# A change to a kernel

A Trainium2 kernel in raw Bass. Each change is traced through the code before it is run; then its result is given, and at the end why.

## The inputs

From the reference program:

~~~python
kernel_name = 'mk_flamingo_gated_d4_seqx_r8_96be85'
~~~

The reference program's inputs, by name, type and shape:

~~~text
x: float32 [4, 256, 256]
ctx_1024: float32 [4, 256, 128]
g_xattn: float32 [4]
g_ffn: float32 [4]
L0_xattn_Wq: float32 [128, 128]
L0_xattn_bq: float32 [128]
L0_xattn_Wk: float32 [128, 128]
L0_xattn_bk: float32 [128]
L0_ffn_gate_w: float32 [64, 256]
L0_ffn_w_gate: float32 [64, 256, 128]
L0_ffn_w_up: float32 [64, 256, 128]
L0_ffn_w_down: float32 [64, 128, 256]
L1_xattn_in_proj_w: float32 [256, 128]
L1_xattn_conv_w: float32 [256, 4]
L1_xattn_conv_b: float32 [256]
L1_xattn_x_proj_w: float32 [40, 256]
L1_xattn_dt_proj_w: float32 [256, 8]
L1_xattn_dt_proj_b: float32 [256]
L1_xattn_A_log: float32 [256, 16]
L1_xattn_D: float32 [256]
L1_ffn_A: float32 [64, 16, 256]
L1_ffn_B: float32 [64, 256, 16]
L1_ffn_W: float32 [256, 256]
L1_ffn_bias: float32 [256]
L2_xattn_Wq: float32 [256, 2048]
L2_xattn_Wk: float32 [128, 2048]
L2_xattn_Wv: float32 [128, 2048]
L2_xattn_Wo: float32 [2048, 256]
L2_xattn_gq: float32 [128]
L2_xattn_gk: float32 [128]
L2_ffn_Wr: float32 [8, 256]
L2_ffn_Wg: float32 [8, 176, 256]
L2_ffn_Wu: float32 [8, 176, 256]
L2_ffn_Wd: float32 [8, 256, 176]
L2_ffn_Wsg: float32 [352, 256]
L2_ffn_Wsu: float32 [352, 256]
L2_ffn_Wsd: float32 [256, 352]
L3_xattn_in_proj_w: float32 [256, 128]
L3_xattn_conv_w: float32 [256, 1, 4]
L3_xattn_conv_b: float32 [256]
L3_xattn_x_proj_w: float32 [40, 256]
L3_xattn_dt_proj_w: float32 [256, 8]
L3_xattn_dt_proj_b: float32 [256]
L3_xattn_A_log: float32 [256, 16]
L3_xattn_D: float32 [256]
L3_ffn_gate_w: float32 [32, 256]
L3_ffn_Wg: float32 [32, 256, 96]
L3_ffn_Wu: float32 [32, 256, 96]
L3_ffn_Wd: float32 [32, 96, 256]
L3_ffn_cWg: float32 [16, 256, 128]
L3_ffn_cWu: float32 [16, 256, 128]
L3_ffn_cWd: float32 [16, 128, 256]
~~~

## The kernel

This version passes the check below. Parts that the changes do not touch are left out, as marked.

~~~python
from contextlib import ExitStack
import concourse.bass as bass
from concourse import mybir
F32 = mybir.dt.float32
BF16 = mybir.dt.bfloat16
I32 = mybir.dt.int32
U32 = mybir.dt.uint32
ALU = mybir.AluOpType
ACT = mybir.ActivationFunctionType
AX_X = mybir.AxisListType.X
ds = bass.ds
P = 128
B, S, D = 4, 256, 256
C = 128
T = B * S
NT = T // P
HD = D // P
TPB = S // P
HALF = 512
# ... lines 20 to 23 left out
ARENA = 32768
class Link:
    def __init__(self, eng, sem):
        self.eng, self.sem, self.base, self.i, self.per, self.n = eng, sem, 0, None, 0, 0
# ... lines 28 to 33 left out
    def __call__(self, ins):
        ins.then_inc(self.sem, 1)
        if self.i is None:
            self.base += 1
            self.eng.wait_ge(self.sem, self.base)
        else:
            self.n += 1
            self.eng.wait_ge(self.sem, self.i * self.per + (self.base + self.n))
def flamingo_kernel(nc, A, out):
    with ExitStack() as ctx:
        def sb(name, shape, dt=F32):
            return ctx.enter_context(nc.sbuf_tensor(name, shape, dt))
        def sem(name):
            return ctx.enter_context(nc.semaphore(name))
        ctx.enter_context(nc.allow_non_contiguous_dma(reason="small parameters, loaded once"))
        bank = [ctx.enter_context(nc.psum_tensor(f"bank{i}", [P, HALF], F32)) for i in range(8)]
# ... lines 50 to 61 left out
        arena = sb("arena", [P, ARENA])
        def area(at, *shape):
            n = 1
            for k in shape:
                n *= k
            assert at + n <= ARENA, (at, n)
            v = arena[:, at:at + n]
            if len(shape) == 2:
                v = v.rearrange("p (a b) -> p a b", a=shape[0])
            elif len(shape) == 3:
                v = v.rearrange("p (a b c) -> p a b c", a=shape[0], b=shape[1])
            return v
# ... lines 74 to 114 left out
        def prep_pe(pe, first, last_group):
            if first == 0:
                pe.wait_ge(s_const, 2)
            for n in range(first, last_group):
                blocks, dst = prep_groups[n]
# ... lines 120 to 134 left out
        def prep_act(act, first, last_group):
            for n in range(first, last_group):
                blocks, dst = prep_groups[n]
                act.wait_ge(s_prep_t, n + 1)
                nc.scalar.copy(dst, bank[n % 2][0:dst.shape[0], 0:dst.shape[1]]).then_inc(s_prep, 1)
        def gate_act(act):
            act.wait_ge(s_ld_g, 32)
            nc.scalar.activation(tanh_g[:, :, :], gates[:, :, :], ACT.Tanh).then_inc(s_gate, 1)
# ... lines 143 to 193 left out
        at = SSM_AT
# ... lines 195 to 204 left out
        at = ssm_tmp
# ... lines 206 to 253 left out
        def ssm_loads_sp(sp):
            for m, name in enumerate(SSM):
# ... lines 256 to 265 left out
                for dst, src in loads:
                    sp.dma_start(dst, src).then_inc(s_ld_ssm, 16)
# ... lines 268 to 274 left out
        def ssm_in_pe(pe, m):
            if m:
                pe.wait_ge(s_ssm_y, B * HC)
                pe.wait_ge(s_f0_ye, PAIRS)
# ... lines 279 to 318 left out
        def ssm_dt_pe(pe, m):
# ... lines 320 to 326 left out
            for c in range(HC):
                for h in range(2):
                    nc.tensor.matmul(ssm_bank(2 * c + h)[:, :], dtT[:, HC * m + c, :],
                                     x_dbl[0:DR, h * HALF:(h + 1) * HALF], start=True, stop=True).then_inc(s_sp_dtp, 1)
        def ssm_dt_act(act, m):
            for h in range(2):
# ... lines 333 to 335 left out
                nc.scalar.copy(x_dbl[:, h * HALF:(h + 1) * HALF], ssm_bank(h)[0:DR + 2 * DS, :]).then_inc(s_sp_dbl, 1)
# ... lines 337 to 370 left out
        def ssm_load_sp(sp, m, b, g):
# ... lines 372 to 378 left out
            for k, (dst, sems) in enumerate(((ssm_B, s_ssm_B), (ssm_C, s_ssm_C))):
                src = bc_rows[m][ds(b, 1), k * DS + g * NB:k * DS + (g + 1) * NB, :].rearrange("a n l -> a (n l)")
                sp.dma_start(dst[:, g % 2, :], src.to_broadcast([P, NB * S])).then_inc(sems[g % 2], 16)
# ... lines 382 to 420 left out
        def ssm_hC(eng, ops, m, b, j):
# ... lines 422 to 424 left out
            eng.wait_ge(s_ssm_h, q + 1)
            eng.wait_ge(s_ssm_C[g % 2], turns * 16 + 16)
            if not (isinstance(b, int) and b == 0 and j < 2):
                eng.wait_ge((s_ssm_sum, s_ssm_red)[m], b * GB * HC + (j - 1))
# ... lines 429 to 559 left out
        def l0x_act(act):
            for w in range(2):
                for h in range(2):
                    act.wait_ge(s_l0_qkp, 2 * w + h + 1)
                    dst = (att_q, att_k)[w][:, h * HALF:(h + 1) * HALF]
                    nc.scalar.activation(dst, bank[2 + 2 * w + h][:, :], ACT.Identity,
# ... lines 566 to 583 left out
        def l0x_act_turn(act, b):
# ... lines 585 to 587 left out
            nc.scalar.copy(att_T[:, b % 2, :, :].rearrange("p a b -> p (a b)"), bank[4 + b % 2][:, :]).then_inc(s_l0_attT, 1)
# ... lines 589 to 617 left out
            norm_stats(dve, range(TPB * b, TPB * (b + 1)), s_l0_x, b + 1)
        E0, K0, CAP, F0 = 64, 8, 128, 128
# ... lines 620 to 626 stand in the diff
        f0_left = area(at, NT, E0); at += NT * E0
        f0_eq = area(at, K0, E0); at += K0 * E0
        F0_W = at
        assert F0_W == F0_W_AT
        f0_wg = area(at, RING, 2, D); at += RING * 2 * D
# ... lines 632 to 648 stand in the diff
        iota_e = sb("iota_e", [P, E0])
        iota_c = sb("iota_c", [P, CAP])
        token_1 = sb("token_1", [P, NT])
        slots = sb("slots", [P, E0], I32)
        f0_top = sb("f0_top", [P, NT])
        f0_sum = sb("f0_sum", [P, NT])
        f0_w = sb("f0_w", [P, NT, K0])
        slot_w = sb("slot_w", [P, E0])
        put = sb("put", [P, E0], I32)
        slot_none = sb("slot_none", [P, E0])
        none_row = sb("none_row", [P, 1])
        f0_i = sb("f0_i", [P, NT, K0], U32)
        f0_if = sb("f0_if", [P, NT, K0])
        f0_pos = sb("f0_pos", [P, NT, K0])
# ... lines 663 to 677 left out
        s_f0_xgT = sem("s_f0_xgT")
        s_f0_gu = sem("s_f0_gu")
        s_f0_sg = sem("s_f0_sg")
        s_f0_h = sem("s_f0_h")
# ... lines 682 to 690 stand in the diff
        f0_groups, n_groups = [], 0
        for n in range(PAIRS):
# ... lines 693 to 696 left out
        def f0_const_pool(pool):
            nc.gpsimd.memset(f0_zero, 0.0).then_inc(s_f0_zero, 1)
            nc.gpsimd.iota(none_row[:, :], [[1, 1]], base=T + 1, channel_multiplier=1, allow_small_or_imprecise_dtypes=True)
# ... lines 700 to 703 left out
            nc.gpsimd.iota(iota_e[:, :], [[1, E0]], base=0, channel_multiplier=0, allow_small_or_imprecise_dtypes=True)
            nc.gpsimd.iota(iota_c[:, :], [[1, CAP]], base=0, channel_multiplier=0, allow_small_or_imprecise_dtypes=True)
            nc.gpsimd.iota(token_1[:, :], [[P, NT]], base=1, channel_multiplier=1,
                           allow_small_or_imprecise_dtypes=True).then_inc(s_f0_const, 1)
        def f0_weights_sp(sp):
            def load(n, r):
                for m, (dst, name) in enumerate(((f0_wg, "L0_ffn_w_gate"), (f0_wu, "L0_ffn_w_up"), (f0_wd, "L0_ffn_w_down"))):
# ... lines 711 to 714 left out
                    sp.dma_start(dst[:, r, :, :], src[:, ds(2 * n, 2), :]).then_inc(s_f0_w[r], 16)
            return load
# ... lines 717 to 723 stand in the diff
            sp.wait_ge(s_l0_out, B)
            for n in range(RING):
                load(n, n)
            sp.wait_ge(s_l0_x, B)
# ... lines 728 to 738 stand in the diff
                for b, j in f0_groups[n]:
# ... lines 740 to 750 stand in the diff
            pool.wait_ge(s_f0_slots, 1)
            pool.wait_ge(s_f0_yrows, 16)
            def gather(n):
                if n >= RING:
                    pool.wait_ge(s_f0_T, n - RING + 1)
                for e in range(2):
                    nc.gpsimd.indirect_dma_start(
                        out=f0_xg[:, n % RING, e, :], out_offset=None, in_=y_rows,
                        in_offset=bass.IndirectOffsetOnAxis(ap=slots[:, 2 * n + e:2 * n + e + 1], axis=0),
# ... lines 760 to 774 stand in the diff
                    gather(n)
                if n >= LATE:
                    scatter(n - LATE)
        def f0_pe(pe):
            norm_pe(pe, 1, 1)
            pe.wait_ge(s_yT, NT)
            for i in range(NT):
                for h in range(HD):
                    last = nc.tensor.matmul(bank[2][:, i * E0:(i + 1) * E0], yT[:, h, i * P:(i + 1) * P], gwT[:, h, :],
# ... lines 784 to 788 left out
            for i in range(NT):
                for j in range(i + 1):
                    last = nc.tensor.matmul(bank[3][:, i * E0:(i + 1) * E0], tri[:, :] if j == i else ones_b[:, :],
                                            f0_mask[:, j, :], start=(j == 0), stop=(j == i))
            last.then_inc(s_f0_rank, 1)
            for i in range(NT):
                pe.wait_ge(s_f0_rhs, i + 1)
                pe.wait_ge(s_f0_oc, i + 1)
                for k in range(K0):
                    last = nc.tensor.matmul(bank[2][:, 0:2 * E0], r_oc[:, i % 2, k, :], r_rhs[:, i % 2, k, :],
                                            start=(i == 0 and k == 0), stop=(i == NT - 1 and k == K0 - 1))
                last.then_inc(s_f0_place, 1)
            def turn(n, r, m, tn):
                pe.wait_ge(s_f0_xg[r], tn * 32 + 32)
                if not (isinstance(n, int) and n < 2):
                    pe.wait_ge(s_f0_xgT, n - 1)
# ... lines 805 to 809 left out
            def gate_up(n, r, m, tn):
                pe.wait_ge(s_f0_xgT, n + 1)
                pe.wait_ge(s_f0_w[r], tn * 48 + 48)
                if not (isinstance(n, int) and n < 2):
                    pe.wait_ge(s_f0_h, n - 1)
                for w, wt in enumerate((f0_wg, f0_wu)):
                    for e in range(2):
# ... lines 817 to 823 stand in the diff
                pe.wait_ge(s_f0_h, n + 1)
# ... lines 825 to 831 stand in the diff
                return n, n % RING, n % 2, n // RING
            pe.wait_ge(s_sp_e, 4)
            turn(*args(0))
            pe.wait_ge(s_f0_slots, 2)
            for n in range(PAIRS):
                if n + 1 < PAIRS:
# ... lines 838 to 843 left out
            down(*args(PAIRS - 1))
            for b, j in f0_groups[PAIRS - 1]:
                ssm_pe(pe, 0, b, j)
        def f0_act_eng(act):
            norm_act(act, 1)
            act.wait_ge(s_f0_top, 1)
            for i in range(NT):
                last = nc.scalar.activation(f0_prob[:, i, :], bank[2][:, i * E0:(i + 1) * E0], ACT.Exp,
# ... lines 852 to 854 left out
            for i in range(NT):
# ... lines 856 to 858 left out
                nc.scalar.activation(r_rhs[:, i % 2, :, 0:E0], r_eq[:, i % 2, :, :], ACT.Copy, scale=token_1[:, i:i + 1])
                for k in range(K0):
                    last = nc.scalar.activation(r_rhs[:, i % 2, k, E0:2 * E0], r_eq[:, i % 2, k, :], ACT.Copy,
                                                scale=f0_w[:, i, k:k + 1])
# ... lines 863 to 886 stand in the diff
                    step(n + 1, (n + 1) % RING, (n + 1) % 2)
                silu(n, n % RING, n % 2)
# ... lines 889 to 892 left out
            n = PAIRS - 1
            evict(n, n % RING, n % 2)
        def f0_dve(dve):
# ... lines 896 to 902 left out
            dve_link(nc.vector.tensor_tensor(f0_prob[:, :, :], f0_prob[:, :, :],
                                             f0_sum[:, :].unsqueeze(2).to_broadcast([P, NT, E0]), ALU.mult))
# ... lines 905 to 912 left out
                                    ALU.not_equal).then_inc(s_f0_mask, 1)
            dve_link(nc.vector.tensor_copy(f0_if[:, :, :], f0_i[:, :, :]))
# ... lines 915 to 920 stand in the diff
                nc.vector.tensor_tensor(r_eq[:, i % 2, :, :], iota_e[:, :].unsqueeze(1).to_broadcast([P, K0, E0]),
                                        f0_if[:, i, :].unsqueeze(2).to_broadcast([P, K0, E0]),
                                        ALU.is_equal).then_inc(s_f0_eq, 1)
                dve.wait_ge(s_f0_eq, i + 1)
                dve_link(nc.vector.tensor_tensor(
                    prod, r_eq[:, i % 2, :, :], bank[3][:, i * E0:(i + 1) * E0].unsqueeze(1).to_broadcast([P, K0, E0]),
# ... lines 927 to 930 left out
                nc.vector.tensor_tensor(r_oc[:, i % 2, :, :], iota_c[:, :].unsqueeze(1).to_broadcast([P, K0, CAP]),
                                        f0_pos[:, i, :].unsqueeze(2).to_broadcast([P, K0, CAP]),
                                        ALU.is_equal).then_inc(s_f0_oc, 1)
            dve.wait_ge(s_f0_place, NT)
            dve_link(nc.vector.tensor_scalar(slots[:, :], bank[2][:, 0:E0], 1.0, 0.0, ALU.subtract, ALU.max))
            dve.sem_inc(s_f0_slots, 1)
            dve.wait_ge(s_f0_const, 1)
            dve_link(nc.vector.tensor_scalar(slot_none[:, :], bank[2][:, 0:E0], 0.0, none_row[:, 0:1], ALU.is_equal, ALU.mult))
            nc.vector.scalar_tensor_tensor(out=put[:, :], in0=bank[2][:, 0:E0], scalar=-1.0, in1=slot_none[:, :],
                                           op0=ALU.add, op1=ALU.add)
            dve_link(nc.vector.tensor_scalar(slot_w[:, :], bank[2][:, E0:2 * E0], tanh_g[:, 1, 0:1], None, ALU.mult))
# ... lines 942 to 955 stand in the diff
                    ssm_dt_dve(dve, 0, n, 0)
                elif n < 2 * HC:
# ... lines 958 to 960 left out
                    ssm_dve(dve, 0, b, j)
            ssm_sum_dve(dve, 0, B - 1)
# ... lines 963 to 972 stand in the diff
        CH = AR // P
        l1_back_end = F0_W + 24 * D
# ... lines 975 to 984 stand in the diff
        l1_free = F0_W + NT * S
        l1_PT = area(l1_free, 2, AR)
        l1_eq = area(l1_free + 2 * AR, K1 * A1)
        assert l1_free + 2 * AR + K1 * A1 <= l1_back_end
# ... lines 989 to 993 left out
        l1_v = sb("l1_v", [P, 2, R1])
        l1_bias = sb("l1_bias", [1, D])
        ones_row = sb("ones_row", [1, P])
        ones_col = sb("ones_col", [P, 1])
        s_l1_ld = sem("s_l1_ld")
        s_l1_pt = sem("s_l1_pt")
        s_l1_prep = sem("s_l1_prep")
# ... lines 1001 to 1005 left out
        s_l1_Pt = sem("s_l1_Pt")
        s_l1_PT = sem("s_l1_PT")
# ... lines 1008 to 1027 stand in the diff
                    (loaded, base), count = loads[n]
                    pe.wait_ge(loaded, base + count)
                if n >= 2:
# ... lines 1031 to 1036 left out
                last.then_inc(written[0], 1)
        def turn_act(act, groups, banks, written, copied):
            for n, (blocks, dst) in enumerate(groups):
# ... lines 1040 to 1046 stand in the diff
        def l1_pe(pe):
            norm_pe(pe, 3, 2)
            pe.wait_ge(s_yT, 3 * NT // 2)
            pe.wait_ge(s_l1_prep, len(l1_groups))
            pe.wait_ge(s_sp_e, 8)
            pe.wait_ge(s_ones, 1)
            def vectors(i):
                if i >= 2:
                    pe.wait_ge(s_l1_mv, i - 1)
                for q in range(2):
                    for h in range(HD):
                        last = nc.tensor.matmul(bank[2 + 2 * (i % 2) + q][:, :], yT[:, h, i * P:(i + 1) * P],
                                                l1_AT[:, h, q * HALF:(q + 1) * HALF], start=(h == 0), stop=(h == HD - 1))
                last.then_inc(s_l1_vec, 1)
            vectors(0)
            for i in range(NT):
                if i + 1 < NT:
                    vectors(i + 1)
                dst = bank[i % 2][:, 0:D]
                if i >= 2:
                    pe.wait_ge(s_l1_x, i - 1)
                for h in range(HD):
                    nc.tensor.matmul(dst, yT[:, h, i * P:(i + 1) * P], l1_WT[:, h, :], start=(h == 0), stop=False)
                nc.tensor.matmul(dst, ones_row[0:1, :], l1_bias[0:1, :], start=False, stop=False)
# ... lines 1071 to 1073 left out
                for c in range(CH):
# ... lines 1075 to 1078 left out
                for c in range(CH):
                    last = nc.tensor.matmul(dst, l1_PT[:, i % 2, c * P:(c + 1) * P], l1_BT[:, c, :],
                                            start=False, stop=(c == CH - 1))
                last.then_inc(s_l1_out, 1)
        def l1_act(act):
            norm_act(act, 2)
            def squares(i):
# ... lines 1086 to 1088 left out
                for q in range(2):
                    last = nc.scalar.activation(l1_sq[:, q * HALF:(q + 1) * HALF], bank[2 + 2 * (i % 2) + q][:, :], ACT.Square)
                last.then_inc(s_l1_sq, 1)
            squares(0)
            for i in range(NT):
# ... lines 1094 to 1098 left out
                for q in range(2):
                    last = nc.scalar.copy(l1_PT[:, i % 2, q * HALF:(q + 1) * HALF], bank[6 + q][:, :])
                last.then_inc(s_l1_PT, 1)
        def l1_dve(dve):
# ... lines 1103 to 1105 left out
            def choose(i):
                dve.wait_ge(s_l1_sq, i + 1)
                dve_link(V.tensor_reduce(l1_arrow[:, :], l1_sq.rearrange("p (a r) -> p a r", r=R1), AX_X, ALU.add))
# ... lines 1109 to 1117 left out
                for q in range(2):
                    half = A1 // 2
                    last = V.tensor_tensor(l1_mv[:, q * HALF:(q + 1) * HALF].rearrange("p (a r) -> p a r", r=R1),
                                           bank[2 + 2 * (i % 2) + q][:, :].rearrange("p (a r) -> p a r", r=R1),
                                           l1_mask[:, i % 2, q * half:(q + 1) * half].unsqueeze(2).to_broadcast([P, half, R1]),
# ... lines 1123 to 1125 left out
                dve_link(V.tensor_reduce(l1_v[:, i % 2, :], l1_mv.rearrange("p (a r) -> p r a", r=R1), AX_X, ALU.add))
# ... lines 1127 to 1139 left out
        def l1_pool(pool):
            nc.gpsimd.memset(ones_col[:, :], 1.0)
            nc.gpsimd.memset(ones_row[:, :], 1.0).then_inc(s_ones, 1)
            for i in range(NT):
# ... lines 1144 to 1146 left out
                if i < 2:
                    pool.wait_ge(s_l1_prep, len(l1_groups))
                nc.gpsimd.tensor_tensor(l1_P[:, i % 2, :].rearrange("p (a r) -> p a r", r=R1),
                                        l1_mask[:, i % 2, :].unsqueeze(2).to_broadcast([P, A1, R1]),
                                        l1_v[:, i % 2, :].unsqueeze(1).to_broadcast([P, A1, R1]),
# ... lines 1152 to 1154 left out
        at = l1_free + 2 * AR + K1 * A1
# ... lines 1156 to 1158 left out
        x_kT = area(at, 2, T); at += 2 * T
        x_qT = area(at, 2, T); at += 2 * T
        x_qsq = area(at, T); at += T
        x_P = area(at, 2, TPB * S); at += 2 * TPB * S
        x_PT = area(at, 2, TPB * S); at += 2 * TPB * S
        x_OT = area(at, 2, T); at += 2 * T
# ... lines 1165 to 1167 left out
        assert 2 * NT * 2 * P + NT * P <= l1_free + 2 * AR + K1 * A1
# ... lines 1169 to 1186 left out
        def after(eng, sem_, value):
            if not (isinstance(value, int) and value <= 0):
                eng.wait_ge(sem_, value)
        def x_sp(sp):
# ... lines 1191 to 1196 stand in the diff
                sp.dma_start(x_wkv[:, r, 0:P], A["L2_xattn_Wk"][:, ds(h * P, P)]).then_inc(s_x_w[r], 16)
                sp.dma_start(x_wkv[:, r, P:2 * P], A["L2_xattn_Wv"][:, ds(h * P, P)]).then_inc(s_x_w[r], 16)
# ... lines 1199 to 1203 left out
            def head(i, k):
                h = i * HB + k
                if not (isinstance(h, int) and h >= H - 2):
# ... lines 1207 to 1209 left out
                if k % 2 == 0 and not (isinstance(h, int) and h < 2):
# ... lines 1211 to 1222 left out
        def x_pe(pe):
# ... lines 1224 to 1235 left out
            def q(h, r, n, turns):
# ... lines 1237 to 1239 left out
                for c in range(HD):
                    last = nc.tensor.matmul(bank[2 + n][:, :], x_wq[:, r, c * P:(c + 1) * P],
                                            yT[:, c, n * HALF:(n + 1) * HALF], start=(c == 0), stop=(c == HD - 1))
# ... lines 1243 to 1343 left out
        def x_act(act):
# ... lines 1345 to 1357 left out
            def qcopy(h, r, n):
                act.wait_ge(s_x_q, 2 * h + n + 1)
                after(act, s_x_S, 4 * h - 4)
                nc.scalar.copy(x_qT[:, r, n * HALF:(n + 1) * HALF], bank[2 + n][:, :]).then_inc(s_x_qc, 1)
# ... lines 1362 to 1385 left out
            def ptcopy(s, par):
                act.wait_ge(s_x_Pt, s + 1)
                after(act, s_x_O, s - 1)
                nc.scalar.copy(x_PT[:, par, :], bank[6][:, :]).then_inc(s_x_PTc, 1)
# ... lines 1390 to 1542 left out
        at = 0
# ... lines 1544 to 1546 left out
        g_wbc = area(at, RC, T); at += RC * T
# ... lines 1548 to 1552 left out
        g_sg = area(g_raw, 2, HALF)
        g_m = area(g_raw + 2 * HALF, HALF)
        g_hT = area(g_raw + 3 * HALF, 4, HALF)
# ... lines 1556 to 1566 left out
        g_w = sb("g_w", [P, NT, E2])
        g_wT = ssm_y[0:E2, 0, :, :, :].rearrange(
            "p b c l -> p (b c l)")[:, 0:T]
# ... lines 1570 to 1576 stand in the diff
        s_g_top = (s_l1_sq, NT)
        s_g_exp = (s_l1_mv, NT)
        s_g_w = (s_l1_v, NT)
# ... lines 1580 to 1593 left out
        for raw, dst in ((g_raw_g, g_gT), (g_raw_u, g_uT)):
            for c in range(0, GC, 2):
                cols = sum(HD * g_rows[k] for k in (c, c + 1))
                g_groups.append(([raw[0:g_rows[k], k, h * P:(h + 1) * P] for k in (c, c + 1) for h in range(HD)],
                                 dst[:, c * D:c * D + cols]))
# ... lines 1599 to 1609 left out
        def g_sp(sp):
            sp.wait_ge(s_ssm_red_y, GROUPS)
            pad = FS2 // P * P
            sp.dma_start(g_wr[:, :], A["L2_ffn_Wr"]).then_inc(s_g_ld[0], 16)
            sp.dma_start(e_gw[:, :], A["L3_ffn_gate_w"]).then_inc(s_g_ld[0], 16)
            for dst, name, shared, loaded in ((g_raw_g, "Wg", "Wsg", s_g_ldg), (g_raw_u, "Wu", "Wsu", s_g_ldu)):
                sp.dma_start(dst[:, 0:RC, :], A["L2_ffn_" + name].rearrange("e f d -> (e f) d").rearrange(
                    "(c p) d -> p c d", p=P)).then_inc(loaded[0], 16)
                sp.dma_start(dst[:, RC:GC - 1, :], A["L2_ffn_" + shared][0:pad, :].rearrange("(c p) d -> p c d", p=P)
                             ).then_inc(loaded[0], 16)
                sp.dma_start(dst[0:FS2 - pad, GC - 1, :], A["L2_ffn_" + shared][pad:FS2, :]).then_inc(loaded[0], 16)
# ... lines 1621 to 1627 left out
            for c, p0, p1, e in g_spans:
                sp.dma_start(g_wbc[p0:p1, c, :], w_rows[e:e + 1, :].to_broadcast([p1 - p0, T])
                             ).then_inc((s_g_bc0 if c < FEW else s_g_bc)[0], 16)
        g_steps = [(n, c) for n in range(2) for c in list(range(RC, GC)) + list(range(RC))]
        def g_pe(pe):
            turn_pe(pe, g_groups, (4, 5), s_g_pt, s_g_prep,
                    {0: (s_g_ld, 16 * 2), 2: (s_g_ldg, 16 * 3), 2 + GC // 2: (s_g_ldu, 16 * 3), 2 + GC: (s_g_ldd, 16 * 3)})
# ... lines 1635 to 1675 left out
        def g_act(act):
# ... lines 1677 to 1684 left out
            for t in range(2 * GC):
                if t == 1:
                    wait(act, s_g_wt, 1)
                    for q in range(2):
                        nc.scalar.copy(g_wT[:, q * HALF:(q + 1) * HALF], bank[6 + q][0:E2, :]).then_inc(s_g_wT[0], 1)
# ... lines 1690 to 1694 left out
        def g_dve(dve):
# ... lines 1696 to 1724 left out
            for t in range(2 * GC):
# ... lines 1726 to 1735 left out
                else:
# ... lines 1737 to 1742 left out
                    V.tensor_tensor(h, g_m, g_wbc[:, c, n * HALF:(n + 1) * HALF], ALU.mult).then_inc(s_g_h[0], 1)
# ... lines 1744 to 1748 left out
        TILES = T * K3 // P + E3
        assert TILES == E0 and F3S == P
        at = 0
        e_w = arena[:, at:at + E3 * HD * 2 * F3].rearrange(
            "p (e h n) -> p e h n", e=E3, h=HD); at += E3 * HD * 2 * F3
        e_cw = arena[:, at:at + E3S * HD * 2 * F3S].rearrange("p (e h n) -> p e h n", e=E3S, h=HD); at += E3S * HD * 2 * F3S
# ... lines 1755 to 1788 left out
        s_e_tab = sem("s_e_tab")
        s_e_pad = sem("s_e_pad")
# ... lines 1791 to 1797 stand in the diff
        e_oc = scan_y[:, 0:2 * K3 * P].rearrange("p (r k c) -> p r k c", r=2, k=K3)
        e_ot = scan_y[:, 4 * D:4 * D + 2 * K3 * E0].rearrange("p (r k t) -> p r k t", r=2, k=K3)
        e_rhs = scan_y[:, 6 * D:6 * D + 4 * K3 * E0].rearrange("p (r k t) -> p r k t", r=2, k=K3)
        s_e_xg = [(s, 2 * 16 * PAIRS // RING) for s in s_f0_xg] + [(sem(f"s_e_xg{r}"), 0) for r in range(4, XR)]
# ... lines 1802 to 1810 stand in the diff
            wait(sp, s_g_x, 4)
            for dst, n, name in ((e_w, F3, "W"), (e_cw, F3S, "cW")):
                for w, kind in enumerate("gu"):
                    src = A["L3_ffn_" + name + kind].rearrange("e (h p) i -> p h e i", p=P)
                    for h in range(HD):
                        sp.dma_start(dst[:, :, h, w * n:(w + 1) * n], src[:, h, :, :]).then_inc(s_e_ld[0], 16)
# ... lines 1817 to 1819 left out
            sp.dma_start(e_sums[0][0:T, :].rearrange("(i p) d -> p i d", p=P), x[:, :, :]).then_inc(s_e_init[0], 16)
            sp.wait_ge(s_y, 8 * NT)
            sp.dma_start(y_rows.rearrange("(i p) d -> p i d", p=P), y[:, :, :]).then_inc(s_e_yrows[0], 16)
            for r in range(4):
                wait(sp, s_e_st[r], 16 * TILES // 4)
            for b in range(B):
                tiles = slice(TPB * b, TPB * (b + 1))
                for dst, rows in ((x, e_sums[0]), (e_more, e_sums[1])):
                    sp.dma_start(dst[:, tiles, :], rows[0:T, :].rearrange("(i p) d -> p i d", p=P)[:, tiles, :]
                                 ).then_inc(s_e_more[b][0], 16)
        def e_pool(pool):
# ... lines 1831 to 1833 left out
            def scatter(t):
                wait(pool, s_e_ye, t + 1)
                if t >= 2:
                    wait(pool, s_e_st[(t - 2) % 4], 16 * ((t - 2) // 4 + 1))
                if t == 0:
                    wait(pool, s_e_init, 16)
                nc.gpsimd.indirect_dma_start(
                    out=e_sums[t % 2], out_offset=bass.IndirectOffsetOnAxis(ap=put[:, t:t + 1], axis=0),
                    in_=e_ye[:, t % 4, :], in_offset=None, bounds_check=T + CAP - 1,
                    oob_is_err=True, compute_op=ALU.add).then_inc(s_e_st[t % 4][0], 16)
            LATE = XR + 3
            for t in range(TILES + LATE):
                if t < TILES:
                    if t >= XR:
                        wait(pool, s_e_T, t - XR + 1)
                    nc.gpsimd.indirect_dma_start(
                        out=e_xg[:, t % XR, :], out_offset=None, in_=y_rows,
                        in_offset=bass.IndirectOffsetOnAxis(ap=slots[:, t:t + 1], axis=0),
                        bounds_check=T - 1, oob_is_err=True).then_inc(s_e_xg[t % XR][0], 16)
# ... lines 1853 to 1877 left out
        def e_steps(eng, step):
# ... lines 1879 to 1951 left out
        def e_act(act):
# ... lines 1953 to 1969 left out
            def xgT_copy(t, r):
# ... lines 1971 to 1973 left out
                nc.scalar.copy(e_xgT[:, r, :], bank[r % 2][:, 0:2 * P]).then_inc(s_e_xgT[0], 1)
# ... lines 1975 to 1979 left out
            def hT_copy(t, r):
# ... lines 1981 to 1983 left out
                nc.scalar.copy(e_hT[:, r % 2, :], bank[4 + r % 2][:, 0:2 * P]).then_inc(s_e_hTc[0], 1)
# ... lines 1985 to 1993 left out
        def e_dve(dve):
# ... lines 1995 to 2060 left out
            V.scalar_tensor_tensor(out=put[:, :], in0=bank[5][:, 0:TILES], scalar=-1.0, in1=slot_none[:, :],
# ... lines 2062 to 2078 left out
            def evict(t, r, turns):
                wait(dve, s_e_d, t + 1)
                if not (static(t) and t < 4):
                    wait(dve, s_e_st[r], turns * 16)
# ... lines 2083 to 2089 left out
            for b in range(B):
                wait(dve, s_e_more[b], 32)
                rows = x[:, TPB * b:TPB * (b + 1), :].rearrange("p a n -> p (a n)")
                more = e_more[:, TPB * b:TPB * (b + 1), :].rearrange("p a n -> p (a n)")
                V.tensor_tensor(rows, rows, more, ALU.add).then_inc(s_e_x[0], 1)
# ... lines 2095 to 2101 left out
        dve_link, pool_link, act_link = Link(nc.vector, s_dve), Link(nc.gpsimd, s_pool), Link(nc.scalar, s_act)
        block = ctx.enter_context(nc.Block())
        @block.sync
# ... lines 2105 to 2111 stand in the diff
            e_sp(sp)
            store_sp(sp)
        @block.gpsimd
# ... lines 2115 to 2129 left out
        def _(act):
            prep_act(act, 0, 4)
            gate_act(act)
# ... lines 2133 to 2141 stand in the diff
            g_act(act)
            gated_act(act, 1, 6)
# ... lines 2144 to 2155 left out
        def _(pe):
            prep_pe(pe, 0, 4)
# ... lines 2158 to 2165 stand in the diff
            g_pe(pe)
            gated_pe(pe, 1)
            e_pe(pe)
_OUTS = [((B, S, D), 'float32')]
def kernel(**inputs):
# ... lines 2171 to 2176 left out
    for name in inputs:
        a = _np.ascontiguousarray(inputs[name])
        arrays[f"in_{name}_dram"] = a
        args[name] = nc.dram_tensor(f"in_{name}_dram", a.shape, _mybir.dt.from_np(a.dtype), kind="ExternalInput").ap()
    outs = []
    for i, (shape, dtype) in enumerate(_OUTS):
        dt = _mybir.dt.from_np(_np.dtype(dtype))
        outs.append(nc.dram_tensor(f"out_{i}_dram", shape, dt, kind="ExternalOutput").ap())
# ... lines 2185 to 2187 left out
~~~

## The check

Each version is built for the chip and then run in the instruction-level simulator with its race detector on. The run must end, and the outputs must be finite and agree with the reference within bounds. A version can fail by a data race, a semaphore race, a deadlock, NaN or inf, wrong values, a read of memory that it has not written, or a refusal by the build. The simulator fills memory that was never written with NaN and refuses most reads of bytes that still belong to an earlier tile. The race detector takes semaphore waits and drains, with what follows from them, as order. Queue order serves between TensorE's matmuls and transposes, except in the row-tile case below; on another engine it does not order a compute instruction's write after an earlier compute instruction's read, whatever the distance. It also counts as data races, when nothing orders them, two engines on one PSUM bank and 32-partition quadrant, reads included; two matmuls from different row tiles of one tiling mode into one bank and quadrant; and two Pool instructions in which different Q7 cores both read or both write the same 16 partitions, the cores being counted from each operand's start partition. A wait on an engine's compute instruction covers its earlier compute instructions. Most reads of SBUF or PSUM bytes last written under another tensor's name are refused, padding included.

## Change 1, to the kernel above

~~~diff
--- before.py
+++ after.py
@@ -620,7 +620,8 @@
         PAIRS = E0 // 2
         RING, TURN = 4, 8
         y_rows = nc.dram_tensor("y_rows", [T, D], F32, kind="Internal").ap()
-        f0_sums = [nc.dram_tensor(f"f0_sums{e}", [T + CAP, D], F32, kind="Internal").ap() for e in range(2)]
+        SUMS = 3
+        f0_sums = [nc.dram_tensor(f"f0_sums{e}", [T + CAP, D], F32, kind="Internal").ap() for e in range(SUMS)]
         e_sums = [nc.dram_tensor(f"e_sums{e}", [T + CAP, D], F32, kind="Internal").ap() for e in range(2)]
         at = 0
         f0_prob = area(at, NT, E0); at += NT * E0
@@ -632,17 +633,18 @@
         f0_wu = area(at, RING, 2, D); at += RING * 2 * D
         f0_wd = area(at, RING, 2, D); at += RING * 2 * D
         f0_xg = area(at, RING, 2, D); at += RING * 2 * D
-        f0_xgT = area(at, RING, 2 * D); at += RING * 2 * D
-        f0_sg = area(at, RING, 2 * P); at += RING * 2 * P
-        f0_hT = area(at, RING, 2 * P); at += RING * 2 * P
+        f0_xgT = area(at, 2, 2 * D); at += 2 * 2 * D
+        f0_sg = area(at, 2, 2 * P); at += 2 * 2 * P
+        f0_hT = area(at, 2, 2 * P); at += 2 * 2 * P
         f0_act = area(at, 2 * P); at += 2 * P
         f0_ye = area(at, RING, 2 * D); at += RING * 2 * D
         F0_END = at
-        f0_more = area(F0_W, NT, D)
+        f0_more = area(F0_W, SUMS - 1, NT * D)
         f0_zero = f0_ye.rearrange("p r (i d) -> p (r i) d", d=D)
-        r_oc = f0_xgT.rearrange("p r n -> p (r n)").rearrange("p (r k c) -> p r k c", r=2, k=K0)
         r_rhs = f0_xg.rearrange("p r e d -> p (r e d)").rearrange("p (r k n) -> p r k n", r=2, k=K0)
-        r_eq = f0_hT.rearrange("p r n -> p (r n)").rearrange("p (r k e) -> p r k e", r=2, k=K0)
+        r_at = F0_W + 4 * RING * 2 * D
+        r_oc = arena[:, r_at:r_at + 2 * K0 * CAP].rearrange("p (r k c) -> p r k c", r=2, k=K0)
+        r_eq = arena[:, r_at + 2 * K0 * CAP:r_at + 2 * K0 * (CAP + E0)].rearrange("p (r k e) -> p r k e", r=2, k=K0)
         f0_mask = sb("f0_mask", [P, NT, E0], BF16)
         tri = sb("tri", [P, P], BF16)
         ones_b = sb("ones_b", [P, P], BF16)
@@ -682,9 +684,12 @@
         s_f0_act = sem("s_f0_act")
         s_f0_d = sem("s_f0_d")
         s_f0_ye = sem("s_f0_ye")
-        s_f0_st = [sem(f"s_f0_st{r}") for r in range(RING)]
+        s_f0_sum = [sem(f"s_f0_sum{a}") for a in range(SUMS)]
+        def f0_added(eng, m):
+            eng.wait_ge(s_f0_sum[m % SUMS], 16 * (m // SUMS + 1))
         s_f0_zero = sem("s_f0_zero")
         s_f0_init = sem("s_f0_init")
+        INITS = 9
         s_f0_more = [sem(f"s_f0_more{b}") for b in range(B)]
         s_f0_x = sem("s_f0_x")
         START = 3
@@ -717,7 +722,7 @@
         def f0_sp(sp):
             load = f0_weights_sp(sp)
             sp.wait_ge(s_f0_zero, 1)
-            for rows in (f0_sums[1], e_sums[1]):
+            for rows in f0_sums[1:] + e_sums[1:]:
                 sp.dma_start(rows[0:T, :].rearrange("(i p) d -> p i d", p=P), f0_zero).then_inc(s_f0_init, 16)
             for rows in f0_sums + e_sums:
                 sp.dma_start(rows[T:T + CAP, :], f0_zero[:, 0, :]).then_inc(s_f0_init, 16)
@@ -728,11 +733,22 @@
             sp.dma_start(f0_sums[0][0:T, :].rearrange("(i p) d -> p i d", p=P), x[:, :, :]).then_inc(s_f0_init, 16)
             sp.wait_ge(s_y, 2 * NT)
             sp.dma_start(y_rows.rearrange("(i p) d -> p i d", p=P), y[:, :, :]).then_inc(s_f0_yrows, 16)
+            for h in range(HD):
+                sp.dma_start(l1_Brows.rearrange("p h (a r) -> p h a r", r=R1)[:, h, :, :],
+                             A["L1_ffn_B"].rearrange("a (h p) r -> p h a r", p=P)[:, h, :, :]).then_inc(s_l1_ld, 16)
+            sp.dma_start(l1_bias[:, :], A["L1_ffn_bias"].rearrange("(a n) -> a n", a=1)).then_inc(s_l1_ld, 16)
             ssm_bc_sp(sp, 0)
             for n in range(PAIRS):
                 if n + RING < PAIRS:
                     sp.wait_ge(s_f0_d, n + 1)
                     load(n + RING, n % RING)
+                if n == 10:
+                    A_rows = A["L1_ffn_A"].rearrange("a r h -> (a r) h").rearrange("(c p) h -> p c h", p=P)
+                    sp.dma_start(l1_Arows[0], A_rows[:, 0:6, :]).then_inc(s_l1_ld, 16)
+                    sp.dma_start(l1_Arows[1], A_rows[:, 6:8, :]).then_inc(s_l1_ld, 16)
+                if n == PAIRS - 1:
+                    sp.wait_ge(s_f0_d, PAIRS - RING + 1)
+                    sp.dma_start(l1_Wrows, A["L1_ffn_W"].rearrange("(c p) h -> p c h", p=P)).then_inc(s_l1_ld, 16)
                 if n == START - 1:
                     ssm_load_sp(sp, 0, 0, 0)
                     ssm_load_sp(sp, 0, 0, 1)
@@ -740,11 +756,12 @@
                     g = b * GB + j // HC + 2
                     if j % HC == HC - 1 and g < B * GB:
                         ssm_load_sp(sp, 0, g // GB, g % GB)
-            for r in range(RING):
-                sp.wait_ge(s_f0_st[r], 32 * (PAIRS // RING))
+            for m in range(E0 - SUMS, E0):
+                f0_added(sp, m)
             for b in range(B):
                 tiles = slice(TPB * b, TPB * (b + 1))
-                for dst, rows in ((x, f0_sums[0]), (f0_more, f0_sums[1])):
+                for a, rows in enumerate(f0_sums):
+                    dst = x if a == 0 else f0_more[:, a - 1, :].rearrange("p (i d) -> p i d", d=D)
                     sp.dma_start(dst[:, tiles, :], rows[0:T, :].rearrange("(i p) d -> p i d", p=P)[:, tiles, :]
                                  ).then_inc(s_f0_more[b], 16)
         def f0_pool(pool):
@@ -760,15 +777,16 @@
                         bounds_check=T - 1, oob_is_err=True).then_inc(s_f0_xg[n % RING], 16)
             def scatter(n):
                 pool.wait_ge(s_f0_ye, n + 1)
-                if n:
-                    pool.wait_ge(s_f0_st[(n - 1) % RING], 32 * ((n - 1) // RING + 1))
-                else:
-                    pool.wait_ge(s_f0_init, 16 * 7)
+                if n == 0:
+                    pool.wait_ge(s_f0_init, 16 * INITS)
                 for e in range(2):
+                    m = 2 * n + e
+                    if m >= SUMS:
+                        f0_added(pool, m - SUMS)
                     nc.gpsimd.indirect_dma_start(
-                        out=f0_sums[e], out_offset=bass.IndirectOffsetOnAxis(ap=put[:, 2 * n + e:2 * n + e + 1], axis=0),
+                        out=f0_sums[m % SUMS], out_offset=bass.IndirectOffsetOnAxis(ap=put[:, m:m + 1], axis=0),
                         in_=f0_ye[:, n % RING, e * D:(e + 1) * D], in_offset=None, bounds_check=T + CAP - 1,
-                        oob_is_err=True, compute_op=ALU.add).then_inc(s_f0_st[n % RING], 16)
+                        oob_is_err=True, compute_op=ALU.add).then_inc(s_f0_sum[m % SUMS], 16)
             LATE = RING + 2
             for n in range(PAIRS + LATE):
                 if n < PAIRS:
@@ -817,7 +835,7 @@
                         for h in range(HD):
                             last = nc.tensor.matmul(bank[2 + m][:, (2 * w + e) * P:(2 * w + e + 1) * P],
                                                     wt[:, r, e, h * P:(h + 1) * P],
-                                                    f0_xgT[:, r, (2 * e + h) * P:(2 * e + h + 1) * P],
+                                                    f0_xgT[:, m, (2 * e + h) * P:(2 * e + h + 1) * P],
                                                     start=(h == 0), stop=(h == HD - 1))
                 last.then_inc(s_f0_gu, 1)
             def down(n, r, m, tn):
@@ -825,7 +843,7 @@
                 if not (isinstance(n, int) and n < 2):
                     pe.wait_ge(s_f0_ye, n - 1)
                 for e in range(2):
-                    last = nc.tensor.matmul(bank[4 + m][:, e * D:(e + 1) * D], f0_hT[:, r, e * P:(e + 1) * P],
+                    last = nc.tensor.matmul(bank[4 + m][:, e * D:(e + 1) * D], f0_hT[:, m, e * P:(e + 1) * P],
                                             f0_wd[:, r, e, :], start=True, stop=True)
                 last.then_inc(s_f0_d, 1)
             def args(n):
@@ -863,24 +881,25 @@
                 last.then_inc(s_f0_rhs, 1)
             def step(n, r, m):
                 act.wait_ge(s_f0_T, n + 1)
-                if not (isinstance(n, int) and n < RING):
-                    act.wait_ge(s_f0_gu, n - (RING - 1))
-                nc.scalar.copy(f0_xgT[:, r, :], bank[m][:, :]).then_inc(s_f0_xgT, 1)
+                if n >= 2:
+                    act.wait_ge(s_f0_gu, n - 1)
+                nc.scalar.copy(f0_xgT[:, m, :], bank[m][:, :]).then_inc(s_f0_xgT, 1)
             def silu(n, r, m):
                 act.wait_ge(s_f0_gu, n + 1)
-                if not (isinstance(n, int) and n < RING):
-                    act.wait_ge(s_f0_h, n - (RING - 1))
-                nc.scalar.activation(f0_sg[:, r, :], bank[2 + m][:, 0:2 * P], ACT.Tanh,
+                if n >= 2:
+                    act.wait_ge(s_f0_h, n - 1)
+                nc.scalar.activation(f0_sg[:, m, :], bank[2 + m][:, 0:2 * P], ACT.Tanh,
                                      scale=0.5).then_inc(s_f0_sg, 1)
             def evict(n, r, m):
                 act.wait_ge(s_f0_d, n + 1)
                 if n >= RING:
-                    act.wait_ge(s_f0_st[r], 32 * (n // RING))
+                    f0_added(act, 2 * (n - RING))
+                    f0_added(act, 2 * (n - RING) + 1)
                 for e in range(2):
                     last = nc.scalar.activation(f0_ye[:, r, e * D:(e + 1) * D], bank[4 + m][:, e * D:(e + 1) * D], ACT.Copy,
                                                 scale=slot_w[:, 2 * n + e:2 * n + e + 1])
                 last.then_inc(s_f0_ye, 1)
-            act.wait_ge(s_f0_init, 16 * 7)
+            act.wait_ge(s_f0_init, 16 * INITS)
             step(0, 0, 0)
             for n in range(PAIRS):
                 if n + 1 < PAIRS:
@@ -915,6 +934,7 @@
             dve.wait_ge(s_f0_const, 1)
             dve.wait_ge(s_f0_rank, 1)
             prod = f0_left.rearrange("p i e -> p (i e)").rearrange("p (k e) -> p k e", k=K0)
+            dve.wait_ge(s_f0_init, 16 * (INITS - 1))
             for i in range(NT):
                 if i >= 2:
                     dve.wait_ge(s_f0_rhs, i - 1)
@@ -942,14 +962,14 @@
             dve.sem_inc(s_f0_slots, 1)
             def mult(n, r, m):
                 dve.wait_ge(s_f0_sg, n + 1)
-                if not (isinstance(n, int) and n < RING):
-                    dve.wait_ge(s_f0_d, n - (RING - 1))
+                if n >= 2:
+                    dve.wait_ge(s_f0_d, n - 1)
                 if not (isinstance(n, int) and n < 1):
                     dve.wait_ge(s_f0_h, n)
-                nc.vector.scalar_tensor_tensor(out=f0_act, in0=f0_sg[:, r, :], scalar=1.0, in1=bank[2 + m][:, 0:2 * P],
+                nc.vector.scalar_tensor_tensor(out=f0_act, in0=f0_sg[:, m, :], scalar=1.0, in1=bank[2 + m][:, 0:2 * P],
                                                op0=ALU.add, op1=ALU.mult).then_inc(s_f0_act, 1)
                 dve.wait_ge(s_f0_act, n + 1)
-                nc.vector.scalar_tensor_tensor(out=f0_hT[:, r, :], in0=f0_act, scalar=0.5, in1=bank[2 + m][:, 2 * P:4 * P],
+                nc.vector.scalar_tensor_tensor(out=f0_hT[:, m, :], in0=f0_act, scalar=0.5, in1=bank[2 + m][:, 2 * P:4 * P],
                                                op0=ALU.mult, op1=ALU.mult).then_inc(s_f0_h, 1)
             for n in range(PAIRS):
                 if n < HC:
@@ -963,10 +983,11 @@
             ssm_in_dve(dve, 1)
             ssm_conv_dve(dve, 1, 0, range(DC))
             for b in range(B):
-                dve.wait_ge(s_f0_more[b], 32)
+                dve.wait_ge(s_f0_more[b], 16 * SUMS)
                 rows = x[:, TPB * b:TPB * (b + 1), :].rearrange("p a n -> p (a n)")
-                more = f0_more[:, TPB * b:TPB * (b + 1), :].rearrange("p a n -> p (a n)")
-                nc.vector.tensor_tensor(rows, rows, more, ALU.add).then_inc(s_f0_x, 1)
+                more = f0_more[:, :, TPB * b * D:TPB * (b + 1) * D]
+                dve_link(nc.vector.tensor_tensor(rows, rows, more[:, 0, :], ALU.add))
+                nc.vector.tensor_tensor(rows, rows, more[:, 1, :], ALU.add).then_inc(s_f0_x, 1)
                 norm_stats(dve, range(TPB * b, TPB * (b + 1)), s_f0_x, b + 1)
         A1, R1, K1 = 64, 16, 4
         AR = A1 * R1
@@ -975,10 +996,10 @@
         l1_AT = area(l1_back_end, HD, AR)
         l1_BT = area(l1_back_end + 2048, CH, D)
         l1_raw = l1_back_end + 4096
-        l1_Arows = area(l1_raw, CH, D)
-        l1_Brows = area(l1_raw + 2048, HD, AR)
-        l1_Wrows = area(0, HD, D)
-        l1_WT = area(512, HD, D)
+        l1_Brows = area(F0_END, HD, AR)
+        l1_Arows = (area(0, 6, D), area(F0_END + HD * AR, 2, D))
+        l1_Wrows = f0_wd[:, 0, :, :]
+        l1_WT = area(0, HD, D)
         l1_sq = area(l1_raw, AR)
         l1_mv = area(l1_raw + 1024, AR)
         l1_P = area(l1_raw + 2048, 2, AR)
@@ -1008,20 +1029,14 @@
         s_l1_out = sem("s_l1_out")
         s_l1_x = sem("s_l1_x")
         s_ones = sem("s_ones")
-        l1_groups = [([l1_Arows[:, 4 * q + i, h * P:(h + 1) * P] for i in range(4)], l1_AT[:, h, q * HALF:(q + 1) * HALF])
+        def l1_Arow(c):
+            return l1_Arows[c // 6][:, c % 6, :]
+        l1_groups = [([l1_Arow(4 * q + i)[:, h * P:(h + 1) * P] for i in range(4)], l1_AT[:, h, q * HALF:(q + 1) * HALF])
                      for h in range(HD) for q in range(2)]
         l1_groups += [([l1_Brows[:, jh, (2 * q + i) * P:(2 * q + i + 1) * P] for i in range(2) for jh in range(HD)],
                        l1_BT[:, 2 * q:2 * q + 2, :].rearrange("p a b -> p (a b)")) for q in range(CH // 2)]
         l1_groups += [([l1_Wrows[:, jh, h * P:(h + 1) * P] for h in range(HD) for jh in range(HD)],
                        l1_WT.rearrange("p a b -> p (a b)"))]
-        def l1_loads_sp(sp):
-            sp.dma_start(l1_Brows.rearrange("p h (a r) -> p h a r", r=R1)[:, 0, :, :],
-                         A["L1_ffn_B"].rearrange("a (h p) r -> p h a r", p=P)[:, 0, :, :]).then_inc(s_l1_ld, 16)
-            sp.dma_start(l1_Brows.rearrange("p h (a r) -> p h a r", r=R1)[:, 1, :, :],
-                         A["L1_ffn_B"].rearrange("a (h p) r -> p h a r", p=P)[:, 1, :, :]).then_inc(s_l1_ld, 16)
-            sp.dma_start(l1_Arows, A["L1_ffn_A"].rearrange("a r h -> (a r) h").rearrange("(c p) h -> p c h", p=P)).then_inc(s_l1_ld, 16)
-            sp.dma_start(l1_Wrows, A["L1_ffn_W"].rearrange("(c p) h -> p c h", p=P)).then_inc(s_l1_ld, 16)
-            sp.dma_start(l1_bias[:, :], A["L1_ffn_bias"].rearrange("(a n) -> a n", a=1)).then_inc(s_l1_ld, 16)
         def turn_pe(pe, groups, banks, written, copied, loads={}):
             for n, (blocks, dst) in enumerate(groups):
                 if n in loads:
@@ -1040,7 +1055,7 @@
                 act.wait_ge(written[0], written[1] + n + 1)
                 nc.scalar.copy(dst, bank[banks[n % 2]][0:dst.shape[0], 0:dst.shape[1]]).then_inc(copied[0], 1)
         def l1_prep_pe(pe):
-            pe.wait_ge(s_l1_ld, 16 * 5)
+            pe.wait_ge(s_l1_ld, 16 * 6)
             turn_pe(pe, l1_groups, (2, 3), (s_l1_pt, 0), (s_l1_prep, 0))
         def l1_prep_act(act):
             turn_act(act, l1_groups, (2, 3), (s_l1_pt, 0), (s_l1_prep, 0))
@@ -1191,6 +1206,7 @@
             sp.dma_start(x_gqk[:, 0:1], A["L2_xattn_gq"].rearrange("(p a) -> p a", a=1)).then_inc(s_x_g, 16)
             sp.dma_start(x_gqk[:, 1:2], A["L2_xattn_gk"].rearrange("(p a) -> p a", a=1)).then_inc(s_x_g, 16)
             wq = A["L2_xattn_Wq"].rearrange("(h p) n -> p h n", h=HD)
+            sp.wait_ge(s_l1_prep, len(l1_groups))
             sp.wait_ge(s_f0_x, B)
             def load(h, r):
                 sp.dma_start(x_wq[:, r, :].rearrange("p (h n) -> p h n", h=HD), wq[:, :, ds(h * P, P)]).then_inc(s_x_w[r], 16)
@@ -1570,7 +1586,7 @@
         w_rows = nc.dram_tensor("w_rows", [E2, T], F32, kind="Internal").ap()
         def wait(eng, signal, value):
             eng.wait_ge(signal[0], signal[1] + value)
-        s_g_ld = (s_l1_ld, 16 * 5)
+        s_g_ld = (s_l1_ld, 16 * 6)
         s_g_pt = (s_l1_pt, len(l1_groups))
         s_g_prep = (s_l1_prep, len(l1_groups))
         s_g_logit = (s_l1_vec, NT)
@@ -1791,7 +1807,7 @@
         s_e_logit, s_e_top, s_e_exp, s_e_mask, s_e_rank = (
             (s, 1) for s in (s_f0_logit, s_f0_top, s_f0_exp, s_f0_mask, s_f0_rank))
         s_e_yrows, s_e_slots = (s_f0_yrows, 16), (s_f0_slots, 2)
-        s_e_init = (s_f0_init, 16 * 7)
+        s_e_init = (s_f0_init, 16 * INITS)
         s_e_ot, s_e_rhs, s_e_oc, s_e_place = (s_f0_eq, NT), (s_f0_rhs, NT), (s_f0_oc, NT), (s_f0_place, NT)
         e_lowf = sb("e_lowf", [P, NT, K3])
         e_hif = sb("e_hif", [P, NT, K3])
@@ -1802,9 +1818,9 @@
         s_e_T, s_e_xgT, s_e_gu, s_e_sg, s_e_mul, s_e_Ht, s_e_d, s_e_ye = (
             (s, PAIRS) for s in (s_f0_T, s_f0_xgT, s_f0_gu, s_f0_sg, s_f0_h, s_f0_act, s_f0_d, s_f0_ye))
         s_e_hTc = (s_x_O, H * B)
-        s_e_st = [(s, 32 * PAIRS // RING) for s in s_f0_st]
+        s_e_st = [(sem(f"s_e_st{r}"), 0) for r in range(4)]
         s_e_ld = (s_x_w[0], 48 * H // 2)
-        s_e_more = [(s, 32) for s in s_f0_more]
+        s_e_more = [(s, 16 * SUMS) for s in s_f0_more]
         s_e_x = (s_f0_x, B)
         EL = 10
         def e_sp(sp):
@@ -2105,7 +2121,6 @@
         def _(sp):
             prep_sp(sp)
             f0_sp(sp)
-            l1_loads_sp(sp)
             ssm_bc_sp(sp, 1)
             x_sp(sp)
             g_sp(sp)
@@ -2133,9 +2148,9 @@
             l0x_act(act)
             f0_act_eng(act)
             ssm_in_act(act, 1)
+            l1_prep_act(act)
             gated_act(act, 0, 2)
             ssm_u_act(act, 1)
-            l1_prep_act(act)
             ssm_dt_act(act, 1)
             l1_act(act)
             x_act(act)
@@ -2158,8 +2173,8 @@
             l0x_pe(pe)
             f0_pe(pe)
             ssm_in_pe(pe, 1)
+            l1_prep_pe(pe)
             gated_pe(pe, 0)
-            l1_prep_pe(pe)
             ssm_dt_pe(pe, 1)
             l1_pe(pe)
             x_pe(pe)
~~~

### Trace

1. Hunks, in order.
- Sums: `f0_sums` grows from two to `SUMS = 3` DRAM tensors.
- Arena: `f0_xgT`, `f0_sg` and `f0_hT` shrink from four slots to two. `f0_more` becomes `[P, 2, 2048]`. `r_oc` and `r_eq` become raw arena slices from `r_at`.
- Semaphores: `s_f0_st[4]` becomes `s_f0_sum[3]` with the helper `f0_added`, and `INITS = 9`.
- `f0_sp`: more zero fills, and the L1 loads of B, bias, A and W move inside. The tail waits on sums and reads back three tensors.
- `f0_pool`: sum index m % 3, with a wait on m - 3.
- PE, ACT and DVE: index m replaces r in the two-slot buffers. DVE gains `dve.wait_ge(s_f0_init, 16 * (INITS - 1))`.
- Combine: two adds per batch.
- L1: new places for A, B, W and WT, and six loads. `l1_prep` moves ahead of `gated`. `x_sp` waits for `s_l1_prep`.
- Layer e: new `s_e_st`, new bases.

2. Addresses in fp32 elements. The base F0_W = 512 * 3 = 1536.
- wg 1536..3584, wu ..5632, wd ..7680, xg ..9728.
- xgT 9728..10752, sg ..11264, hT ..11776, act ..12032, ye 12032..14080 (F0_END).
- r_at = 1536 + 8192 = 9728. r_oc 9728..11776, r_eq 11776..12800.
So r_eq now lies over `f0_act` and the first 768 elements of `f0_ye`, which is also `f0_zero`.

3. Count of the init DMAs. `f0_sums[1:] + e_sums[1:]` gives 2 + 1 = 3. `f0_sums + e_sums` pads give 5. The copy of x into `f0_sums[0]` gives 1. The total is 9, so INITS agrees. ACT and Pool wait for 144, the full count, which closes cleanly.

4. Does the DVE's r_eq write come after the eight DMAs that read `f0_zero`? The guard is 16 * 8 = 128 on `s_f0_init`, yet nine DMAs of `f0_sp` increment that semaphore. The SP sequence is `wait_ge(s_f0_zero, 1)`, three fills, five pads, `wait_ge(s_l0_out, B)`, weight loads, `wait_ge(s_l0_x, B)`, then the ninth DMA. None of these waits concerns `s_f0_init`. The ninth may therefore be in flight while some of the eight are incomplete. 128 can then be reached by the ninth plus seven others, or by partial completions.

5. Could something else order the ninth? It is issued once `s_l0_x` reaches B, and norm statistics for the new y follow on that count. The DVE reaches the new wait after `s_f0_const` and `s_f0_rank`, which rest on Pool constants and on PE transposes of y. Neither follows from a zero fill's completion, and nothing puts the ninth issue after the DVE wait. The Trainium skill's DMA page states that completion is not FIFO per issuing engine, and that two in-flight DMAs sharing one semaphore can meet a partial wait early. Being issued earlier on SP does not help. The question stays open as a failure: the wait at 128 can be met by different increments.

6. Consequence: `r_eq[:, 0]` is written at 11776.., and `f0_zero` at 12032.. may still be read by a fill. Slot 0 covers 11776..12288, so even the first trip overlaps.

7. Two-slot buffers. `step(n)` for n = 2 waits gu >= 1, so gate_up(0) has read xgT slot 0. At n = 31 it waits gu >= 30, pair 29 done. `silu(n)` waits h >= n - 1. `mult(n)` waits d >= n - 1, so down(n-2) is done with hT. All uses are indexed by m, and the `step`, `silu` and `mult` waits close this.

8. Sums. m = 0, 1, 2 go without a wait after 144; m = 3 waits `s_f0_sum[0] >= 16`. For m = 63: f0_added(60) waits sum 0 >= 16 * 21. Each sum has one scatter in flight, so those counts are unambiguous. The tail waits m = 61, 62, 63: 21, 21, 22 times 16. Sum 0 takes 22 scatters, the others 21, so every scatter is covered.

9. Evict n = 4 waits m = 0 and 1; scatter(0) is issued by Pool at iteration 6, after gather(6), which needs T >= 3. ACT and PE reach that without evict(4). No cycle here.

10. Overlaps when f0 begins. `f0_xgT` over r_oc: step(0) waits `s_f0_T`, and turn(0) follows the place matmuls on PE. `f0_ye` over r_eq: evict waits `s_f0_d`, behind `s_f0_slots`, `s_f0_place` and `s_f0_rhs`. Closed.

11. L1 loads: B 2, bias 1, A 2, W 1 make 6, wait 96. A[0] covers 0..1536 and is issued at n = 10 after d >= 11, far past the routing reads. W goes to wd slot 0 (5632..6144) after d >= 29, so down(28) has finished. B covers 14080..16128 and A[1] 16128..16640; whether SSM buffers lie there depends on `SSM_AT`, which is left out.

12. `l1_WT` 0..512 overwrites A rows only after the ninth group's `s_l1_pt`, behind groups 0 to 3 on PE. AT at 7680..9728 and BT at 9728..11776 cover f0 buffers; PE has passed `pe.wait_ge(s_f0_ye, PAIRS)` in `ssm_in_pe(pe, 1)` first. Banks 2 and 3 against the SSM input banks: the deciding lines are left out.

13. Combine. `f0_more` 1536..5632 misses wd, so it does not hit W. Shapes are [P, 512] on both sides, the first add is linked, and 48 per batch equals 16 * SUMS. The e bases (48, new `s_e_st` at 0, init 144) agree.

14. Weighing. The buffer rotation, sum counts and L1 moves close on printed lines; two placement questions rest on unseen lines. What remains is the DVE wait for 8 of 9 unordered DMA completions on one semaphore. It is a property of the ordering on every schedule, and the ambiguous wait comes before the overlapping write it should protect. The forecast is a semaphore race on `s_f0_init`, with the r_eq against `f0_zero` data race as its shadow.

Verdict before the run: it fails with a semaphore race (chance of passing: 27 in 100).

### Result

The version failed with a semaphore race.

~~~text
SemaphoreRace: DVE (I-4728) waits for semaphore $187 s_f0_init >= 128, which can be met by SP (I-78) (incremented it to 16), SP (I-79) (incremented it to 32), SP (I-80) (incremented it to 48), SP (I-81) (incremented it to 64), SP (I-82) (incremented it to 80), SP (I-83) (incremented it to 96), SP (I-84) (incremented it to 112), SP (I-85) (incremented it to 128) and also by SP (I-79) (incremented it to 32), SP (I-80) (incremented it to 48), SP (I-81) (incremented it to 64), SP (I-82) (incremented it to 80), SP (I-83) (incremented it to 96), SP (I-84) (incremented it to 112), SP (I-85) (incremented it to 128), SP (I-100) (incremented it to 144): on hardware the wait may pass after either.
~~~

## Trying a fix

Trace step 4 found this fault. The DVE wait of 16 * (INITS - 1) = 128 on `s_f0_init` can be met by SP I-78 to I-85, or by I-79 to I-85 plus I-100, the ninth DMA, so one fill may still read `f0_zero`. A wait for all nine leaves no choice.

~~~diff
--- before.py
+++ after.py
@@ -935,5 +935,5 @@
             dve.wait_ge(s_f0_rank, 1)
             prod = f0_left.rearrange("p i e -> p (i e)").rearrange("p (k e) -> p k e", k=K0)
-            dve.wait_ge(s_f0_init, 16 * (INITS - 1))
+            dve.wait_ge(s_f0_init, 16 * INITS)
             for i in range(NT):
                 if i >= 2:
~~~

Nine DMAs give exactly 144, so each must have landed before `r_eq` is written over `f0_zero`; ACT and Pool already use this count. Layer e adds to the semaphore only much later. The ninth DMA follows `s_l0_x` and rests on no printed routing result, so a deadlock is unlikely. The remaining risk is a hidden fault: `l1_prep` now precedes `gated` on banks 2 and 3, and L1 rows at 14080 to 16640 rest on left-out placements. Chance of passing: 77 in 100.

The patched version passed the check.

The run confirms that waiting for all nine DMAs removes the semaphore race. The placements that the forecast left open passed in the simulator; the patched version was not run on a chip. The patch cures the fault but orders more than needed: the ninth DMA reads `x`, not `f0_zero`, so DVE can no longer write `r_eq` while that copy is in flight. The rest of the change stays, and no other printed place shows the slip.

## Why change 1 failed

A wait for part of a semaphore's DMA increments is safe only when the uncounted one is ordered after the wait or after the counted ones; here it is after neither. The detector applies this rule, and the Trainium skill's DMA page supports it. On a chip harm is possible (not run): DVE could overwrite zeros that a late fill still reads, and wrong initial rows would enter the sums. The first kernel waited for all seven DMAs and kept `r_eq` in `f0_hT`, off the zeros.

The trace in hindsight. The forecast was right. Step 4 decided it, and step 5 looked for a line ordering the ninth DMA against the wait and found none; the message settles its doubt. The data race of steps 6 and 14 is the consequence of the early wait; the patched version does not have it, since DVE there waits for all nine DMAs, the eight fills among them. Steps 11 and 12 left the SSM placement and banks 2 and 3 to lines not printed; the patched version keeps those placements and passed in the simulator.

To carry over. When a change adds a wait for fewer DMA completions than one semaphore will receive, list every DMA that increments it and check that each later one is ordered after the wait or after the completions that the wait counts. SP issue order does not make the first eight completions the first 128 counts.
